# A change to a kernel

A Trainium2 kernel in raw Bass. Each change is traced through the code before it is run; then its result is given, and at the end why.

## The inputs

From the reference program:

~~~python
kernel_name = 'mk_adaln_ffn_d4_seqx_r4_4dc4d3'
~~~

The reference program's inputs, by name, type and shape:

~~~text
x: float32 [32, 64, 1024]
cond_512: float32 [32, 128]
L0_cond_weights: float32 [4, 64, 64, 3]
L0_cond_biases: float32 [4, 64]
L0_cond_mod_w: float32 [4, 64, 128]
L0_cond_mod_b: float32 [4, 64]
L0_ffn_weight: float32 [1024, 1024]
L0_ffn_bias: float32 [1024]
L1_cond_weights: float32 [4, 64, 64, 3]
L1_cond_biases: float32 [4, 64]
L1_cond_mod_w: float32 [4, 64, 128]
L1_cond_mod_b: float32 [4, 64]
L1_ffn_base_w: float32 [1024, 1024]
L1_ffn_base_b: float32 [1024]
L1_ffn_A: float32 [64, 1024]
L1_ffn_B: float32 [16, 1024, 64]
L1_ffn_router_w: float32 [16, 1024]
L2_cond_weights: float32 [4, 64, 64, 3]
L2_cond_biases: float32 [4, 64]
L2_cond_mod_w: float32 [4, 64, 128]
L2_cond_mod_b: float32 [4, 64]
L2_ffn_W_base: float32 [1024, 1024]
L2_ffn_b_base: float32 [1024]
L2_ffn_W_router: float32 [8, 1024]
L2_ffn_b_router: float32 [8]
L2_ffn_lora_A: float32 [8, 1024, 16]
L2_ffn_lora_B: float32 [8, 16, 1024]
L3_cond_weights: float32 [4, 64, 64, 3]
L3_cond_biases: float32 [4, 64]
L3_cond_mod_w: float32 [4, 64, 128]
L3_cond_mod_b: float32 [4, 64]
L3_ffn_U1: float32 [1024, 256]
L3_ffn_V1: float32 [256, 5504]
L3_ffn_U2: float32 [2752, 256]
L3_ffn_V2: float32 [256, 1024]
L3_ffn_b1: float32 [5504]
L3_ffn_b2: float32 [1024]
~~~

## The kernel

This version passes the check below. Parts that the changes do not touch are left out, as marked.

~~~python
import itertools
from contextlib import ExitStack
import numpy as np
import concourse.bass as bass
from concourse import mybir
F32 = mybir.dt.float32
F32R = mybir.dt.float32r
BF16 = mybir.dt.bfloat16
I32 = mybir.dt.int32
U32 = mybir.dt.uint32
ALU = mybir.AluOpType
ACT = mybir.ActivationFunctionType
AX_X = mybir.AxisListType.X
AX_XY = mybir.AxisListType.XY
RED = bass.bass_isa.ReduceOp
DEPTH = 4
P = 128
B = 32
C = 64
L = 1024
NP = B // 2
KB = L // P
HALF = 512
STYLE = 128
NCONV = 4
TAPS = 3
W_SCALE = 1.0 / float(np.sqrt(C * TAPS ** 2))
EPS = 1e-8
FP8_MAX = 448.0
R1, E1 = 64, 16
R2, E2 = 16, 8
RANK, INTER = 256, 2752
NIB = (INTER + P - 1) // P
LAST_I = INTER - (NIB - 1) * P
SMALL = {1: R1 + E1, 2: E2 + E2 * R2}
# ... lines 36 to 41 stand in the diff
        eng.wait_ge(sem, value)
class Steps:
    def __init__(self, sem):
        self.sem, self.n = sem, 0
    def __call__(self, eng, ins):
        self.n += 1
        ins.then_inc(self.sem, 1)
        eng.wait_ge(self.sem, self.n)
def pairs_of(t, h):
    return t.rearrange("p (n two) -> p two n", two=2)[:, h, :]
def outer(t, n):
    return t.unsqueeze(2).broadcast_to([t.shape[0], t.shape[1], n])
def outer2(t, m, n):
    return t.unsqueeze(2).unsqueeze(3).broadcast_to([t.shape[0], t.shape[1], m, n])
def by_planes(t):
    return t.rearrange("p (m s) -> p s m", s=2)
def in_planes(t):
    return t.rearrange("p (s m) -> p s m", s=2)
def over_pairs(eng, iteration):
    iteration(0, True, 3)
    with eng.Fori(1, NP - 3) as p:
        iteration(p, False, 3)
    for ahead in (2, 1, 0):
        iteration(NP - 1 - ahead, False, ahead)
def carry_over(g, dst, src, one):
    for _ in src.shape[2:]:
        one = one.unsqueeze(2)
    return g.tensor_tensor(dst, src, one.broadcast_to(src.shape), ALU.mult)
def take_edges(g, XE, p, row, one):
    planes = in_planes(row)
    carry_over(g, XE[:, bass.ds(p, 1), 0, 2:XW].rearrange("p a (m s) -> p (a s) m", s=2), planes[:, :, 0:4],
               one)
    return carry_over(g, XE[:, bass.ds(p, 1), 2, 0:XW - 2].rearrange("p a (m s) -> p (a s) m", s=2),
                      planes[:, :, HALF - 4:HALF], one)
class Constants:
    def __init__(self, tile):
        self.XE = tile("XE", [P, NP, 3, XW])
# ... lines 79 to 81 left out
        self.s_x, self.s_u, self.s_p, self.s_v = (tile(n, [P, DEPTH, B]) for n in ("s_x", "s_u", "s_p", "s_v"))
        self.a2e, self.be2e, self.a3e, self.be3e, self.dem3e = (
            tile(n, [P, DEPTH, B]) for n in ("a2e", "be2e", "a3e", "be3e", "dem3e"))
        self.in0, self.a1, self.be1 = (tile(n, [P, DEPTH, NP]) for n in ("in0", "a1", "be1"))
        self.edge2 = tile("edge2", [P, DEPTH, B, 2])
        self.Z = tile("Z", [P, DEPTH, TAPS, C])
        self.c_part = [tile("c_hi", [P, CW], F32R), tile("c_lo", [P, CW], F32R)]
        self.xin = tile("xin", [P, 2, HALF])
# ... lines 90 to 99 left out
def program(nc, d, xs):
    with ExitStack() as root:
# ... lines 102 to 107 left out
        ps = root.enter_context(nc.psum_tensor("ps", [P, 8, HALF], F32))
        K = Constants(lambda name, shape, dt=F32: root.enter_context(nc.sbuf_tensor(name, shape, dt)))
        packs = packed(xs[4])
        nbuf = 0
        for layer in range(DEPTH):
            with ExitStack() as keep:
                kept = {}
                def keep_sb(name, shape, dt):
                    kept[name] = keep.enter_context(nc.sbuf_tensor(f"{name}_{layer}", shape, dt))
                if layer == 0:
# ... lines 118 to 122 left out
                    keep_sb("xpl", [P, 2, HALF], F32)
# ... lines 124 to 127 left out
                if layer == 3:
                    keep_sb("pt_hi", [P, 2, B * C], F32R)
                    keep_sb("pt_lo", [P, 2, B * C], F32R)
# ... lines 131 to 143 left out
def prepare(nc, d, x_src, packs, K, kept, sem, steps, ps):
    with ExitStack() as ctx:
        def sb(name, shape, dt=F32):
            return ctx.enter_context(nc.sbuf_tensor("p_" + name, shape, dt))
        style = sb("style", [P, B])
# ... lines 149 to 154 left out
        S = sb("S", [P, DEPTH, NCONV, B])
        S2 = sb("S2", [P, DEPTH, NCONV, B])
        var = sb("var", [P, DEPTH, NCONV, B])
        std = sb("std", [P, DEPTH, NCONV, B])
        dem = sb("dem", [P, DEPTH, NCONV, B])
        tmp = sb("tmp", [P, DEPTH, NCONV, B])
# ... lines 161 to 175 left out
        lo, hi, both = slice(0, C), slice(C, P), slice(0, P)
# ... lines 177 to 180 left out
        def _(sp):
# ... lines 182 to 195 left out
            sp.dma_start(K.XE[:, :, 0, 2:XW], rows[:, :, 0:XW - 2]).then_inc(sem("l0_xe_loaded"), 16)
            sp.dma_start(K.XE[:, :, 2, 0:XW - 2], rows[:, :, L - XW + 2:L]).then_inc(sem("l0_xe_loaded"), 16)
# ... lines 198 to 208 left out
        def _(pe):
            pe.wait_ge(style_loaded, n_style)
            for l in range(DEPTH):
                for i in range(NCONV):
                    k = (l * NCONV + i) * B
                    last = nc.tensor.matmul(ps[:, 5, k:k + B], mod_w[:, l, i, :, :].rearrange("s h c -> s (h c)"),
                                            style[:, :], start=True, stop=True)
            last.then_inc(style_ps, 1)
            pe.wait_ge(c3_ready, 1)
            for l in range(DEPTH):
                for t in range(2):
                    k = (2 * l + t) % 4 * P
                    last = nc.tensor.transpose(ps[:, 7 if l < 2 else 4, k:k + P],
                                               c_full[:, l, C3 + t * P:C3 + (t + 1) * P], K.ident[:, :])
                if l % 2:
                    last.then_inc(c3t_ps, 1)
            pe.wait_ge(demod_in, 1)
            for l in range(DEPTH):
                for i in range(NCONV):
                    k = (l * NCONV + i) * B
                    last = nc.tensor.matmul(ps[:, 6, k:k + B], wsq[:, l, i, :, :].rearrange("p h c -> p (h c)"),
                                            S2[0:C, l, i, :], start=True, stop=True)
            last.then_inc(demod_ps, 1)
        @block.scalar
        def _(act):
# ... lines 234 to 241 left out
            def copy(dst, src):
                return nc.scalar.activation(dst, src, ACT.Copy)
# ... lines 244 to 260 left out
            for h, rows in enumerate((lo, hi)):
                for t in range(TAPS):
                    copy(sec(C1, t, rows, h * C, h * C + C), wT[rows, :, 0, t, :])
            for half in range(2):
                act.wait_ge(c3t_ps, half + 1)
                last = copy(c_full[:, 2 * half:2 * half + 2, CT:CT + 2 * P],
                            ps[:, 4 if half else 7, :].rearrange("p (l c) -> p l c", l=2))
            last.then_inc(act_built, 1)
# ... lines 269 to 273 left out
            nc.scalar.activation(K.c_part[0][:, :], c_full[:, 0, :], ACT.Copy).then_inc(hi0_ready, 1)
        @block.vector
        def _(dve):
            def step(ins):
                steps["dve"](dve, ins)
# ... lines 279 to 284 left out
            step(v.tensor_tensor(S[:, :, :, :].rearrange("p l i b -> p (l i) b"),
                                 ps[:, 5, :].rearrange("p (k b) -> p k b", b=B),
                                 outer(mod_b[:, :, :].rearrange("p l i -> p (l i)"), B), ALU.add))
# ... lines 288 to 297 left out
            def put(dst, *terms):
                if len(terms) == 1:
                    step(v.tensor_copy(dst, terms[0]))
                    return
                step(v.tensor_tensor(dst, terms[0], terms[1], ALU.add))
                for t in terms[2:]:
                    step(v.tensor_tensor(dst, dst, t, ALU.add))
# ... lines 305 to 310 left out
            for tap in range(-1, 2):
                for par in range(2):
                    put(sec(CU, tap + 1, both, par * C, par * C + C), *up(both, upn, par, tap))
                put(sec(UT, 0, lo, (2 - tap) * C, (3 - tap) * C), *up(lo, upt, 0, tap))
                put(sec(UT, 0, hi, (3 - tap) * C, (4 - tap) * C), *up(hi, upt, 1, tap))
# ... lines 316 to 325 left out
            def times_bias(dst, t, i, factor):
                step(v.scalar_tensor_tensor(dst, t, factor, outer(K.cbias[:, :, i], B), ALU.mult, ALU.mult))
# ... lines 328 to 330 left out
            step(v.tensor_tensor(K.s_u[:, :, :], dem[:, :, 0, :], dem[:, :, 1, :], ALU.mult))
# ... lines 332 to 335 left out
            for h in range(2):
                rows = slice(C * h, C * h + C)
                step(v.tensor_copy(K.in0[rows, :, :], halves(S[rows, :, 0, :])[:, :, h, :]))
                step(v.tensor_copy(K.a1[rows, :, :], halves(K.s_u[rows, :, :])[:, :, h, :]))
# ... lines 340 to 348 left out
            v.tensor_tensor(K.c_part[1][:, :], c_full[:, 0, :], K.c_part[0][:, :].bitcast(F32), ALU.subtract)
        @block.gpsimd
        def _(pool):
            def step(ins):
                steps["pool"](pool, ins)
# ... lines 354 to 361 left out
            def copy(dst, src):
                step(g.tensor_copy(dst, src))
            def add(dst, a, b):
                step(g.tensor_tensor(dst, a, b, ALU.add))
# ... lines 366 to 383 left out
def conv_phase(nc, layer, d, x_src, x_dst, pack, K, kept, sem, steps, ps):
    g0 = NP * layer
    n = layer + 1
    r0 = g0 - NP
    lay = f"l{layer}_"
    with_ffn = layer in (1, 2)
    with ExitStack() as ctx:
        def sb(name, shape, dt=F32):
            return ctx.enter_context(nc.sbuf_tensor(lay + name, shape, dt))
        def sb2(name, shape):
            return [sb(name + "_hi", shape, F32R), sb(name + "_lo", shape, F32R)]
        XE, ones, ident, c_part, c_raw, xin, Z = K.XE, K.ones, K.ident, K.c_part, K.c_raw, K.xin, K.Z[:, layer]
        s_x, s_u, s_p, s_v, a2e, be2e, a3e, be3e, dem3e, in0, a1, be1, edge2, cbias = (
            t[:, layer] for t in (K.s_x, K.s_u, K.s_p, K.s_v, K.a2e, K.be2e, K.a3e, K.be3e, K.dem3e, K.in0, K.a1,
                                  K.be1, K.edge2, K.cbias))
        EY = sb("EY", [P, 3, 2, B])
        Xs = sb2("x", [P, 2, HALF + 2])
        Us = sb2("u", [P, 2, HALF + 4])
        Zs = sb2("z", [P, 2, TAPS, C])
        As = sb2("a", [P, 2, 4 * C])
        Gs = sb2("g", [P, 2, HALF])
        if layer == 0:
# ... lines 406 to 409 left out
            qv = sb("qv", [P, HALF])
            qm = sb("qm", [P, HALF])
        else:
            stage = sb("stage", [P, SLOTS, KB * SMALL[2] if layer == 2 else L])
        if with_ffn:
            carrier = sb("carrier", [P, 3])
            bias = sb("bias", [P, L])
            wsp = sb2("w", [P, KB, L])
# ... lines 418 to 420 left out
        if layer == 3:
            u1sp = sb2("u1", [P, KB, RANK])
            pr = sb("pr", [P, RANK])
        if layer == 1:
            iota = sb("iota", [P, E1])
            top = sb("top", [P, 8])
            nmax = sb("nmax", [P, 1])
            ex = sb("ex", [P, E1])
            esum = sb("esum", [P, 1])
            prob = sb("prob", [P, E1])
            index = sb("index", [P, 8], U32)
            indexf = sb("indexf", [P, 2])
            den = sb("den", [P, 2])
            pick = sb("pick", [P, 2])
        if layer == 2:
            rank = sb("rank", [P, E2])
            router_bias = sb("router_bias", [P, E2])
            logit = sb("logit", [P, E2])
            cum = [sb(f"cum{i}", [P, 4 + E2]) for i in range(4)]
            sup = sb("sup", [P, E2])
            tau = sb("tau", [P, 4])
            gate = sb("gate", [P, E2])
            hg = sb("hg", [P, E2, R2])
            gsp = sb2("gt", [P, P])
            bsp = sb2("b", [P, L])
        with ExitStack() as early:
            def sb_early(name, shape, dt=F32):
# ... lines 448 to 467 stand in the diff
            m_dram = d["ffn1_m" if layer == 1 else "ffn2_m"].rearrange("(k p) o -> p k o", p=P)
            chunks.append((m_dram, msp, KB * SMALL[layer]))
            for k in range(KB):
                chunks.append((w_dram[k], [t[:, k, :] for t in wsp], L))
        if layer == 2:
            chunks.append((d["ffn2_b"], [t[:, :] for t in bsp], L))
        if layer == 3:
            u_dram = d["ffn3_u1"].rearrange("(a k p) o -> a p k o", p=P, a=2)
            for a in range(2):
                chunks.append((u_dram[a], [t[:, a * 4:a * 4 + 4, :] for t in u1sp], 4 * RANK))
        counts = (0, KB + 1, KB + 2, 2)
        ch0 = sum(counts[:layer])
        pool0 = sum(min(c, POOL_CHUNKS) for c in counts[:layer])
        w0_dram = d["ffn0_w"].rearrange("(k p) o -> k p o", p=P)
        def staged(k):
            src, dst, width = chunks[k]
            flat = stage[:, k % SLOTS, 0:width]
            if len(dst[0].shape) == 3:
                flat = flat.rearrange("p (k o) -> p k o", k=dst[0].shape[1])
            return flat
        def loads_of(k):
            return sum((c - k % SLOTS + SLOTS - 1) // SLOTS for c in counts[1:layer]) + k // SLOTS + 1
        def wait_lo(eng, k):
            if k < POOL_CHUNKS:
                eng.wait_ge(lo_by_pool, pool0 + k + 1)
            else:
# ... lines 494 to 500 left out
        g_done, gh_ready, gl_ready = sem("g_done"), sem("gh_ready"), sem("gl_ready")
# ... lines 502 to 529 left out
        def _(sp):
# ... lines 531 to 576 left out
            else:
                load_next(1, 2 * g0 + 2)
# ... lines 579 to 586 left out
            def iteration(p, first, ahead):
                if layer == 0:
                    if not first:
                        sp.wait_ge(side[2], p)
                    sp.dma_start(stage[:, 0, 0:HALF],
# ... lines 592 to 594 left out
                if ahead > 1 and layer == 0:
                    spread(p + 2, 2 * (g0 + p) + 4)
                    if ahead > 2:
                        load_natural(p + 3)
                elif ahead > 1:
                    load_next(p + 2, 2 * (g0 + p) + 4)
# ... lines 601 to 606 left out
            if layer == 2:
                sp.wait_ge(xl_ready, 2 * (g0 + NP))
# ... lines 609 to 613 left out
        def _(pe):
            def edges_u():
                pe.wait_ge(xe_ready, n)
                k = 0
                for t in range(TAPS):
                    for ws, ms in PASSES:
                        mm = nc.tensor.matmul(
                            ps[:, 3, 0:NP * 3 * UW].rearrange("p (n k) -> p n k", k=UW),
                            c_part[ws][:, C1 + t * P:C1 + (t + 1) * P],
                            XEs[ms][:, :, :, t:t + UW].rearrange("p n s k -> p (n s) k"),
                            start=(k == 0), stop=(k == 8))
                        k += 1
                mm.then_inc(e0_done, 1)
            def edges_p():
                pe.wait_ge(ue_ready, n)
                for h in range(2):
                    rows = slice(h * C, h * C + C)
                    k = 0
                    for t in range(TAPS):
                        for ws, ms in PASSES:
                            mm = nc.tensor.matmul(
                                ps[:, 5 + h, 0:NP * 3 * PW].rearrange("p (n k) -> p n k", k=PW),
                                c_part[ws][rows, CU + t * P:CU + (t + 1) * P], UEs[ms][rows, :, t:t + PW],
                                start=(k == 0), stop=(k == 8))
                            k += 1
                mm.then_inc(e1_done, 1)
            def edges_v():
                pe.wait_ge(pe_ready, n)
                for h in range(2):
                    k = 0
                    for t in range(2):
                        for ws, ms in PASSES:
                            mm = nc.tensor.matmul(
                                ps[:, 5 + h, 0:NP * 3 * PW].rearrange("p (n k) -> p n k", k=PW),
                                c_part[ws][:, C3 + t * P:C3 + (t + 1) * P],
                                PEs[ms][:, h, :].rearrange("p (n k) -> p n k", k=PW + 1)[:, :, t:t + PW],
                                start=(k == 0), stop=(k == 5))
                            k += 1
                mm.then_inc(e2_done, 1)
            def edges_y():
                pe.wait_ge(ve_ready, n)
                k = 0
                for t in range(4):
                    for ws, ms in PASSES:
                        moving = VEs[ms].rearrange("p (b s k) -> p s k b", s=3, k=9)[:, :, t:t + 3:2, :]
                        mm = nc.tensor.matmul(
                            ps[:, 7, 0:6 * B].rearrange("p (s m b) -> p s m b", s=3, m=2),
                            c_part[ws][:, C4 + t * P:C4 + (t + 1) * P], moving,
                            start=(k == 0), stop=(k == 11))
                        k += 1
                mm.then_inc(e3_done, 1)
            def conv0(p):
                for h in range(2):
                    pe.wait_ge(xl_ready, 2 * (g0 + p) + h + 1)
                    wait_pos(pe, gl_ready if h == 0 else ul_ready, 2 * (g0 + p))
                    k = 0
                    for t in range(2):
                        for ws, ms in PASSES:
                            mm = nc.tensor.matmul(ps[:, h, :], c_part[ws][:, B0 + t * P:B0 + (t + 1) * P],
                                                  Xs[ms][:, h, t:t + HALF], start=(k == 0), stop=(k == 5))
                            k += 1
                    mm.then_inc(c0_done, 1)
            def weights_a(p):
                pe.wait_ge(zl_ready, 2 * (g0 + p) + 2)
                wait_pos(pe, gl_ready, 2 * (g0 + p) - 1)
                k = 0
                for t in range(2):
                    for ws, ms in PASSES:
                        mm = nc.tensor.matmul(
                            ps[:, 2, :].rearrange("p (h k c) -> p h k c", h=2, c=C)[:, :, 1 - t:4 - t, :],
                            c_part[ws][:, CT + t * P:CT + (t + 1) * P], Zs[ms][:, :, :, :],
                            start=(k == 0), stop=(k == 5), skip_group_check=True)
                        k += 1
                mm.then_inc(a_done, 1)
            def weights_g(p):
                for h in range(2):
                    if h == 0:
                        pe.wait_ge(al_ready, 2 * (g0 + p) + 2)
                    else:
# ... lines 693 to 704 stand in the diff
                for h in range(2):
                    pe.wait_ge(gl_ready, 2 * (g0 + p) + h + 1)
                    pe.wait_ge(ul_ready, 2 * (g0 + p) + h + 1)
                    if h == 0:
                        wait_pos(pe, hh_ready, g0 + p)
                        wait_pos(pe, hl_ready, g0 + p)
                    k = 0
                    for q in range(-1, 3):
                        at = (4 - 2 * q) * C
                        for ws, ms in PASSES:
                            mm = nc.tensor.matmul(ps[:, 3 + h, :], Gs[ws][:, h, at:at + P],
                                                  Us[ms][:, h, 1 + q:1 + q + HALF], start=(k == 0), stop=(k == 11))
                            k += 1
                    mm.then_inc(m_done, 1)
            def transpose_h(p):
                for h in range(2):
                    pe.wait_ge(hs_patched, 2 * (g0 + p) + h + 1)
                    for k in range(4):
                        mm = nc.tensor.transpose(ps[:, 3 + h, k * P:(k + 1) * P],
                                                 hs[:, h, k * P:(k + 1) * P], ident[:, :])
                mm.then_inc(t_done, 1)
            def ffn(p):
                pe.wait_ge(hl_ready, g0 + p + 1)
                first = isinstance(p, int) and p == 0
                if with_ffn and not first:
                    pe.wait_ge(small_read, r0 + p)
# ... lines 731 to 735 left out
                for b in range(KB):
                    if first and layer == 3 and b % 4 == 0:
                        wait_lo(pe, b // 4)
                    if layer == 3:
                        for ws, ms in PASSES:
                            mm = nc.tensor.matmul(ps[:, 7, 0:RANK], hsp[ws][:, b, :], u1sp[ms][:, b, :],
                                                  start=(k == 0), stop=(k == 3 * KB - 1))
                            k += 1
                    else:
                        for ws, m in ((0, 2 * SMALL[layer]), (1, SMALL[layer])):
                            mm = nc.tensor.matmul(ps[:, 7, 0:m], hsp[ws][:, b, :], both_m[:, b, 0:m],
                                                  start=(k == 0), stop=(k == 2 * KB - 1), skip_group_check=True)
                            k += 1
                mm.then_inc(small_done, 1)
# ... lines 750 to 754 left out
                for b in range(KB):
# ... lines 756 to 761 left out
                    for ws, ms in PASSES:
                        for o in range(2):
                            mm = nc.tensor.matmul(ps[:, 5 + o, :], hsp[ws][:, b, :],
                                                  wsp[ms][:, b, o * HALF:(o + 1) * HALF],
                                                  start=(k == 0), stop=(layer == 1 and k == 3 * KB - 1))
                        k += 1
                if layer == 2:
# ... lines 769 to 771 left out
                    for k, (ws, ms) in enumerate(PASSES):
                        for o in range(2):
                            mm = nc.tensor.matmul(ps[:, 5 + o, :], gsp[ws][:, :],
                                                  bsp[ms][:, o * HALF:(o + 1) * HALF],
                                                  start=False, stop=(k == 2))
                mm.then_inc(ffn_done, 1)
            def transpose_p(p):
                pe.wait_ge(side[0], side0[0] + p + 1)
                for r in range(2):
                    mm = nc.tensor.transpose(ps[:, 7, (2 + r) * P:(3 + r) * P], pr[:, r * P:(r + 1) * P], ident[:, :])
                mm.then_inc(side[1], 1)
# ... lines 783 to 815 left out
            if layer == 3:
                transpose_p(NP - 1)
        @block.scalar
        def _(act):
            def column(t, p, h):
                return t[:, bass.ds(2 * p + h, 1)]
            def split_x(p):
                act.wait_ge(x_loaded, x0 + x_dmas * (p + 1))
                wait_pos(act, c0_done, 2 * (g0 + p))
                for h in range(2):
                    nc.scalar.activation(Xs[0][:, h, 1:HALF + 1], xin[:, h, :], ACT.Copy,
                                         scale=column(s_x, p, h)).then_inc(xh_ready, 1)
            def split_z(p):
                wait_pos(act, a_done, g0 + p)
                for h in range(2):
                    nc.scalar.activation(Zs[0][:, h, :, :], Z[:, :, :], ACT.Copy,
                                         scale=column(s_v, p, h)).then_inc(zh_ready, 1)
            def read_a(p):
                act.wait_ge(a_done, g0 + p + 1)
                for h in range(2):
                    nc.scalar.activation(As[0][:, h, :], ps[:, 2, h * 4 * C:(h + 1) * 4 * C], ACT.Copy,
                                         scale=column(s_p, p, h)).then_inc(ah_ready, 1)
            def read_u(p):
                for h in range(2):
                    act.wait_ge(c0_done, 2 * (g0 + p) + h + 1)
                    nc.scalar.activation(Us[0][:, h, 1:HALF + 1], ps[:, h, :], ACT.Copy).then_inc(uh_ready, 1)
# ... lines 842 to 849 stand in the diff
                    nc.scalar.activation(hs[:, h, :], ps[:, 3 + h, :], ACT.Identity,
                                         bias=EY[:, 1, 0, bass.ds(h * NP + p, 1)],
                                         scale=dem3e[:, bass.ds(h * NP + p, 1)]).then_inc(hs_ready, 1)
            def split_h(p):
                act.wait_ge(t_done, g0 + p + 1)
                if layer > 0:
                    dst = hsp[0][:, :, :]
                else:
                    dst = kept["H_all"][:, bass.ds(p, 1), :].rearrange("p a (k t) -> p (a k) t", k=KB)
                nc.scalar.activation(dst.rearrange("p k (h c) -> p h k c", h=2),
                                     ps[:, 3:5, :].rearrange("p h (k c) -> p h k c", c=C),
                                     ACT.Copy).then_inc(hh_ready, 1)
            def chunk(k):
                act.wait_ge(chunk_loaded[k % SLOTS], 16 * loads_of(k))
                nc.scalar.activation(chunks[k][1][0], staged(k), ACT.Copy).then_inc(chunk_hi, 1)
            def tail(p):
                if layer == 1:
                    act.wait_ge(side[0], side0[0] + p + 1)
                    nc.scalar.activation(ex[:, :], small[:, R1:R1 + E1], ACT.Exp, bias=nmax[:, :],
                                         accum_out=esum[:, :]).then_inc(side[1], 1)
                if layer == 2:
                    act.wait_ge(side[1], side0[1] + p + 1)
                    nc.scalar.activation(gsp[0][:, :], ps[:, 7, 3 * P:4 * P], ACT.Copy).then_inc(side[2], 1)
                if layer == 3:
                    act.wait_ge(small_done, r0 + p + 1)
                    nc.scalar.activation(pr[:, :], ps[:, 7, 0:RANK], ACT.Copy).then_inc(side[0], 1)
            def tail_p(p):
                act.wait_ge(side[1], side0[1] + p + 1)
                nc.scalar.activation(kept["pt_hi"][:, :, bass.ds(p * P, P)],
                                     ps[:, 7, 2 * P:4 * P].rearrange("p (r t) -> p r t", r=2),
                                     ACT.Copy).then_inc(side[2], 1)
            def next_weights():
                act.wait_ge(c_loaded, 16 * (layer + 1))
                act.wait_ge(g_done, 2 * (g0 + NP))
                nc.scalar.activation(c_part[0][:, :], c_raw[:, :], ACT.Copy).then_inc(chi_ready, 1)
# ... lines 885 to 896 left out
            def quantise(i):
                act.wait_ge(half_loaded, 16 * (i + 1))
                act.wait_ge(side[3], i + 1)
                nc.scalar.activation(qv[:, :], stage[:, 0, 0:HALF], ACT.Copy, scale=wr[:, :]).then_inc(side[2], 1)
# ... lines 901 to 946 left out
        def _(dve):
            def step(ins):
                steps["dve"](dve, ins)
            v = nc.vector
            lo, hi = slice(0, C), slice(C, P)
            def column(t, p, h):
                return t[:, bass.ds(2 * p + h, 1)]
            def split_x(p):
                for h in range(2):
                    dve.wait_ge(xh_ready, 2 * (g0 + p) + h + 1)
                    v.scalar_tensor_tensor(Xs[1][:, h, 1:HALF + 1], xin[:, h, :], column(s_x, p, h),
                                           Xs[0][:, h, 1:HALF + 1].bitcast(F32), ALU.mult,
                                           ALU.subtract).then_inc(xl_ready, 1)
            def split_z(p):
                for h in range(2):
                    dve.wait_ge(zh_ready, 2 * (g0 + p) + h + 1)
                    v.scalar_tensor_tensor(Zs[1][:, h, :, :].rearrange("p k c -> p (k c)"),
                                           Z[:, :, :].rearrange("p k c -> p (k c)"), column(s_v, p, h),
                                           Zs[0][:, h, :, :].rearrange("p k c -> p (k c)").bitcast(F32), ALU.mult,
                                           ALU.subtract).then_inc(zl_ready, 1)
            def read_a(p):
                dve.wait_ge(ah_ready, 2 * (g0 + p) + 2)
                for h in range(2):
                    v.scalar_tensor_tensor(As[1][:, h, :], ps[:, 2, h * 4 * C:(h + 1) * 4 * C], column(s_p, p, h),
                                           As[0][:, h, :].bitcast(F32), ALU.mult, ALU.subtract).then_inc(al_ready, 1)
            def read_u(p):
                for h in range(2):
                    dve.wait_ge(uh_ready, 2 * (g0 + p) + h + 1)
                    v.tensor_tensor(Us[1][:, h, 1:HALF + 1], ps[:, h, :], Us[0][:, h, 1:HALF + 1].bitcast(F32),
# ... lines 976 to 984 stand in the diff
                    parts = [hsp[i][:, :, :].rearrange("p k (h c) -> p k h c", h=2) for i in range(2)]
                    v.tensor_tensor(parts[1], ps[:, 3:5, :].rearrange("p h (k c) -> p k h c", c=C),
                                    parts[0].bitcast(F32), ALU.subtract).then_inc(hl_ready, 1)
                else:
                    dve.wait_ge(hs_patched, 2 * (g0 + p) + 2)
                    v.tensor_reduce(kept["hmax"][:, bass.ds(p, 1)], hs[:, :, :], AX_XY, ALU.max,
                                    apply_absolute_value=True).then_inc(hl_ready, 1)
            def next_weights():
                dve.wait_ge(chi_ready, layer + 1)
                v.tensor_tensor(c_part[1][:, :], c_raw[:, :], c_part[0][:, :].bitcast(F32),
                                ALU.subtract).then_inc(clo_ready, 1)
            todo = iter(range(POOL_CHUNKS, len(chunks)))
            def some_chunks(count):
                for k in itertools.islice(todo, count):
                    dve.wait_ge(chunk_hi, ch0 + k + 1)
                    v.tensor_tensor(chunks[k][1][1], staged(k), chunks[k][1][0].bitcast(F32),
                                    ALU.subtract).then_inc(lo_by_dve, 1)
            def parts_of(f, t, out):
                step(v.tensor_copy(t[0], f))
                v.tensor_tensor(t[1], f, t[0].bitcast(F32), ALU.subtract).then_inc(out, 1)
            def edges_x():
                if layer == 0:
                    dve.wait_ge(xe_loaded, 32)
                step(v.tensor_tensor(xe_f[:, :, :, :].rearrange("p n s k -> p n (s k)"),
                                     XE[:, :, :, :].rearrange("p n s k -> p n (s k)"), outer(in0, 3 * XW), ALU.mult))
                parts_of(xe_f[:, :, :, :], [t[:, :, :, :] for t in XEs], xe_ready)
            def edges_u():
                dve.wait_ge(e0_done, n)
                step(v.tensor_tensor(ue_f[:, :, :], ps[:, 3, 0:NP * 3 * UW].rearrange("p (n k) -> p n k", n=NP),
                                     outer(a1, 3 * UW), ALU.mult))
                step(v.tensor_tensor(ue_f[:, :, :], ue_f[:, :, :], outer(be1, 3 * UW), ALU.add))
                step(v.memset(ue_f[:, :, 0:3 * UW:3 * UW - 1], 0.0))
                parts_of(ue_f[:, :, :].rearrange("p n (s k) -> p (n s) k", s=3), [t[:, :, :] for t in UEs], ue_ready)
            def edges_p():
                dve.wait_ge(e1_done, n)
                for rows, at in ((lo, 0), (hi, 1)):
                    for h in range(2):
                        own = slice(h * NP, (h + 1) * NP)
                        f = pe_f[rows, h * 3 * NP:(h + 1) * 3 * NP, at:at + PW]
# ... lines 1024 to 1028 left out
                step(v.tensor_tensor(windows[lo, :, 0, 0], windows[lo, :, 0, 0], edge2[lo, :, 0], ALU.subtract))
                step(v.tensor_tensor(windows[hi, :, 2, PW], windows[hi, :, 2, PW], edge2[hi, :, 1], ALU.subtract))
# ... lines 1031 to 1033 left out
            def edges_v():
# ... lines 1035 to 1041 left out
                parts_of(ve_f[:, :, :].rearrange("p b k -> p (b k)"), VEs, ve_ready)
            def edges_y():
                dve.wait_ge(e3_done, n)
                flat = EY[:, :, :, :].rearrange("p s m b -> p (s m) b")
                step(v.tensor_tensor(flat, ps[:, 7, 0:6 * B].rearrange("p (k b) -> p k b", k=6),
                                     dem3e.unsqueeze(1).broadcast_to([P, 6, B]), ALU.mult))
# ... lines 1048 to 1062 left out
            def tail(p):
# ... lines 1064 to 1095 left out
                if layer == 2:
# ... lines 1097 to 1117 left out
                    link(14, v.tensor_scalar(gate[:, :], logit[:, :], tau[:, 3:4], 0.0,
                                             ALU.subtract, ALU.max))
# ... lines 1120 to 1123 left out
                    v.tensor_tensor(gsp[1][:, :], ps[:, 7, 3 * P:4 * P], gsp[0][:, :].bitcast(F32),
                                    ALU.subtract).then_inc(side[3], 1)
# ... lines 1126 to 1132 left out
            def tail_p(p):
                dve.wait_ge(side[2], side0[2] + p + 1)
                cols = bass.ds(p * P, P)
                v.tensor_tensor(kept["pt_lo"][:, :, cols],
                                ps[:, 7, 2 * P:4 * P].rearrange("p (r t) -> p r t", r=2),
                                kept["pt_hi"][:, :, cols].bitcast(F32), ALU.subtract).then_inc(side[3], 1)
# ... lines 1139 to 1143 left out
            def quantise(i):
# ... lines 1145 to 1153 left out
                dst = kept["wq"][:, :, :].rearrange("p k (o m) -> p (k o) m", o=2)[:, bass.ds(i, 1), :]
                v.tensor_tensor(dst.rearrange("p a m -> p (a m)"), qv[:, :], qm[:, :],
                                ALU.subtract).then_inc(side[3], 1)
# ... lines 1157 to 1186 left out
                    read_a(p + 1)
                    split_x(p + 1)
                if ahead > 1:
                    split_z(p + 2)
                if layer == 3:
                    tail_p(p - 1)
                if layer == 0:
                    quantise(p - 1)
                if ahead:
                    read_u(p + 1)
                split_h(p)
                if ahead:
                    read_g(p + 1)
                elif with_ffn:
                    next_weights()
                if layer > 0:
                    tail(p)
            over_pairs(dve, iteration)
            if layer == 0:
                quantise(NP - 1)
            if layer == 3:
                tail_p(NP - 1)
        @block.gpsimd
        def _(pool):
            def step(ins):
                steps["pool"](pool, ins)
# ... lines 1213 to 1218 stand in the diff
                if t is Us[1]:
                    last.then_inc(zeros_ready, 1)
                    pool.wait_ge(zeros_ready, 2 * layer + 1)
                else:
                    step(last)
            step(g.memset(pe_f[:, :, :], 0.0))
            step(g.memset(ve_f[:, :, :], 0.0))
            g.memset(EY[:, :, :, :], 0.0).then_inc(zeros_ready, 1)
            if layer == 0:
                def planes(p):
                    pool.wait_ge(xnat_loaded, 16 * (p + 1))
                    wait_pos(pool, x_loaded, x_dmas * p)
                    carry_over(g, xpl[:, :, :], by_planes(xnat[:, :]), ones[:, :]).then_inc(xpl_ready, 1)
                planes(1)
            def chunk(k):
                pool.wait_ge(chunk_hi, ch0 + k + 1)
                g.tensor_tensor(chunks[k][1][1], staged(k), chunks[k][1][0].bitcast(F32),
                                ALU.subtract).then_inc(lo_by_pool, 1)
            if with_ffn:
                pool.wait_ge(bias_loaded, 16 * n)
                step(g.tensor_copy(in_planes(bias[:, :]), by_planes(bias_n[:, :])))
            for k in range(min(POOL_CHUNKS, len(chunks))):
                chunk(k)
            pool.wait_ge(ey_ready, n)
            def patch(p):
                for h in range(2):
                    pool.wait_ge(hs_ready, 2 * (g0 + p) + h + 1)
                    carry_over(g, hs[:, h, :].rearrange("p (a b) -> p a b", b=2)[:, 0:HALF // 2:HALF // 2 - 1, :],
# ... lines 1247 to 1262 left out
def fp8_ffn(nc, d, x_src, x_dst, K, kept, sem, steps, ps):
    H_all, wq, hmax, w_inv = (kept[n] for n in ("H_all", "wq", "hmax", "w_inv"))
    with ExitStack() as ctx:
# ... lines 1266 to 1331 left out
        def _(act):
            act.wait_ge(sem("c_loaded"), 16)
            nc.scalar.activation(K.c_part[0][:, :], K.c_raw[:, :], ACT.Copy).then_inc(sem("chi_ready"), 1)
            act.wait_ge(inv_ready, 1)
            def body(p, s, first):
                if not first:
                    act.wait_ge(quant_ready, p - 1)
                nc.scalar.activation(value[:, s, :].unsqueeze(1), H_all[:, bass.ds(p, 1), :], ACT.Copy,
                                     scale=inv[:, 1:2]).then_inc(value_ready, 1)
            turns(act, body)
        @block.vector
        def _(dve):
# ... lines 1344 to 1346 left out
            v.tensor_tensor(K.c_part[1][:, :], K.c_raw[:, :], K.c_part[0][:, :].bitcast(F32),
                            ALU.subtract).then_inc(sem("clo_ready"), 1)
# ... lines 1349 to 1353 left out
            def quantise(p, s, first):
# ... lines 1355 to 1365 left out
                v.tensor_tensor(quant[:, s, :, :].rearrange("p k t -> p (k t)"), value[:, s, :],
                                magic[:, s, :], ALU.subtract).then_inc(quant_ready, 1)
# ... lines 1368 to 1391 left out
        def _(pe):
            def body(p, s, first):
# ... lines 1394 to 1396 left out
                for k in range(KB):
                    for o in range(2):
                        mm = nc.tensor.matmul(ps[:, 2 * s + o, :], quant[:, s, k, :],
                                              wq[:, k, o * HALF:(o + 1) * HALF],
                                              start=(k == 0), stop=(k == KB - 1))
                mm.then_inc(mm_done, 1)
            turns(pe, body)
def expert_delta(nc, d, x_src, x_dst, K, kept, sem, steps, ps):
    comb, res = kept["comb"], kept["res"]
    with ExitStack() as ctx:
# ... lines 1407 to 1416 left out
        (b_hi, b_lo, g_ready, t_done, gh_ready, gl_ready, mm_done, xo_ready, edges_taken) = (
            sem("e_" + s) for s in ("b_hi", "b_lo", "g_ready", "t_done", "gh_ready", "gl_ready",
# ... lines 1419 to 1446 left out
        def _(pe):
            def transposes(p, s, first):
                pe.wait_ge(g_ready, p + 1)
                if not (isinstance(p, int) and p == 0):
                    pe.wait_ge(gl_ready, p)
# ... lines 1452 to 1456 left out
            def product(p, s, first):
                pe.wait_ge(gl_ready, p + 1)
# ... lines 1459 to 1461 left out
                for k in range(KB):
                    for ws, ms in PASSES:
                        for o in range(2):
                            mm = nc.tensor.matmul(ps[:, 2 + 2 * s + o, :], gsp[ws][:, s, k, :],
                                                  bsp[ms][:, k, o * HALF:(o + 1) * HALF],
                                                  start=(n == 0), stop=(n == 3 * KB - 1))
                        n += 1
                mm.then_inc(mm_done, 1)
# ... lines 1470 to 1484 left out
        def _(act):
            def hi(p, s, first):
# ... lines 1487 to 1489 left out
                nc.scalar.activation(gsp[0][:, s, :, :], ps[:, 0:2, :].rearrange("p c (k t) -> p (c k) t", t=P),
                                     ACT.Copy).then_inc(gh_ready, 1)
            hi(0, 0, True)
            for k in range(KB):
                act.wait_ge(loaded[k % 2], 16 * (k // 2 + 1))
                nc.scalar.activation(bsp[0][:, k, :], stage[:, k % 2, :], ACT.Copy).then_inc(b_hi, 1)
# ... lines 1496 to 1500 left out
        def _(dve):
# ... lines 1502 to 1508 left out
            def lo(p, s):
                dve.wait_ge(gh_ready, p + 1)
                v.tensor_tensor(gsp[1][:, s, :, :], ps[:, 0:2, :].rearrange("p c (k t) -> p (c k) t", t=P),
                                gsp[0][:, s, :, :].bitcast(F32), ALU.subtract).then_inc(gl_ready, 1)
# ... lines 1513 to 1525 left out
            for k in range(KB):
                dve.wait_ge(b_hi, k + 1)
                v.tensor_tensor(bsp[1][:, k, :], stage[:, k % 2, :], bsp[0][:, k, :].bitcast(F32),
                                ALU.subtract).then_inc(b_lo, 1)
# ... lines 1530 to 1554 left out
def gated_ffn(nc, d, x_src, x_dst, kept, sem, steps, ps):
    pt = [kept["pt_hi"], kept["pt_lo"]]
    T = B * C // 2
    NT = T // P
    with ExitStack() as ctx:
# ... lines 1560 to 1570 left out
        gate = sb("gate", [P, 2, HALF])
        prod = sb("prod", [P, 2, HALF])
        asp = [sb("a_hi", [P, 2, HALF], F32R), sb("a_lo", [P, 2, HALF], F32R)]
# ... lines 1574 to 1629 left out
        def _(pe):
            for half in range(2):
                def gate_up(n, s, g, short):
# ... lines 1633 to 1637 left out
                    cols = slice(half * T + g * HALF, half * T + (g + 1) * HALF)
                    for gu in range(2):
                        k = 0
                        for r in range(2):
                            for ws, ms in PASSES:
                                mm = nc.tensor.matmul(ps[0:m, 2 * g + gu, :], v1sp[ws][:, s, r, gu, 0:m],
                                                      pt[ms][:, r, cols], start=(k == 0), stop=(k == 5))
                                k += 1
                    mm.then_inc(gu_done, 1)
                def project(i, n, s, g, short):
# ... lines 1648 to 1652 left out
                    for r in range(2):
                        for k, (ws, ms) in enumerate(PASSES):
                            mm = nc.tensor.matmul(ps[:, 4 + 2 * g + r, :],
                                                  u2sp[ws][0:m, s, r * P:(r + 1) * P],
                                                  asp[ms][0:m, g, :], start=(start and k == 0),
                                                  stop=(short and k == 2))
                    mm.then_inc(z_done, 1)
# ... lines 1660 to 1674 left out
                for t in range(NT):
# ... lines 1676 to 1679 left out
                    for r in range(2):
                        for ws, ms in PASSES:
                            for o in range(2):
                                mm = nc.tensor.matmul(ps[:, 2 * s + o, :], zsp[ws][:, r, t * P:(t + 1) * P],
                                                      v2sp[ms][:, r, o * HALF:(o + 1) * HALF],
                                                      start=(k == 0), stop=(k == 5))
                            k += 1
                    mm.then_inc(o_done, 1)
        @block.scalar
        def _(act):
            def split_v1(n, s, short):
# ... lines 1691 to 1694 left out
                nc.scalar.activation(v1sp[0][:, s, :, :, 0:m].rearrange("p r g i -> p (r g) i"),
                                     v1[:, s, :, :, 0:m].rearrange("p r g i -> p (r g) i"),
                                     ACT.Copy).then_inc(w_hi, 1)
            def split_u2(n, s, short):
# ... lines 1699 to 1701 left out
                nc.scalar.activation(u2sp[0][0:m, s, :], u2[0:m, s, :], ACT.Copy).then_inc(w_hi, 1)
# ... lines 1703 to 1706 left out
            def act_hi(n, g, m):
# ... lines 1708 to 1710 left out
                nc.scalar.activation(asp[0][0:m, g, :], prod[0:m, g, :], ACT.Copy).then_inc(ah_ready, 1)
            act.wait_ge(const_loaded, 48)
            nc.scalar.activation(v2sp[0][:, :, :], v2[:, :, :], ACT.Copy).then_inc(v2_hi, 1)
            for half in range(2):
# ... lines 1715 to 1728 left out
                for g in range(2):
# ... lines 1730 to 1732 left out
                    nc.scalar.activation(zsp[0][:, :, g * HALF:(g + 1) * HALF], ps[:, 4 + 2 * g:6 + 2 * g, :],
                                         ACT.Copy).then_inc(zh_ready, 1)
        @block.vector
        def _(dve):
            v = nc.vector
            dve.wait_ge(v2_hi, 1)
            v.tensor_tensor(v2sp[1][:, :, :], v2[:, :, :], v2sp[0][:, :, :].bitcast(F32),
                            ALU.subtract).then_inc(v2_lo, 1)
            def split_v1(n, s, short):
                m = rows_of(short)
                dve.wait_ge(w_hi, 2 * n + 1)
                v.tensor_tensor(v1sp[1][:, s, :, :, 0:m].rearrange("p r g i -> p (r g) i"),
                                v1[:, s, :, :, 0:m].rearrange("p r g i -> p (r g) i"),
                                v1sp[0][:, s, :, :, 0:m].rearrange("p r g i -> p (r g) i").bitcast(F32),
                                ALU.subtract).then_inc(w_lo, 1)
            def split_u2(n, s, short):
                m = rows_of(short)
                dve.wait_ge(w_hi, 2 * n + 2)
                v.tensor_tensor(u2sp[1][0:m, s, :], u2[0:m, s, :], u2sp[0][0:m, s, :].bitcast(F32),
                                ALU.subtract).then_inc(w_lo, 1)
# ... lines 1753 to 1758 left out
            for half in range(2):
# ... lines 1760 to 1771 left out
                for g in range(2):
                    dve.wait_ge(zh_ready, 2 * half + g + 1)
                    v.tensor_tensor(zsp[1][:, :, g * HALF:(g + 1) * HALF], ps[:, 4 + 2 * g:6 + 2 * g, :],
                                    zsp[0][:, :, g * HALF:(g + 1) * HALF].bitcast(F32),
                                    ALU.subtract).then_inc(zl_ready, 1)
# ... lines 1777 to 1787 left out
        def _(pool):
# ... lines 1789 to 1791 left out
            for half in range(2):
                def body(i, n, s, first, short):
                    m = rows_of(short)
                    for g in range(2):
                        pool.wait_ge(ah_ready, 2 * n + g + 1)
                        nc.gpsimd.tensor_tensor(asp[1][0:m, g, :], prod[0:m, g, :],
                                                asp[0][0:m, g, :].bitcast(F32),
                                                ALU.subtract).then_inc(al_ready, 1)
# ... lines 1800 to 1804 left out
def layouts(x):
    def f(a):
        return np.ascontiguousarray(a)
    out = {"x": f(x["x"].reshape(B * C, L)), "style": f(x["cond_512"].T), "ident": np.eye(P, dtype=np.float32),
# ... lines 1809 to 1820 left out
    out["ffn0_w_halves"] = f(w0.reshape(KB, P, 2, HALF).transpose(0, 2, 1, 3).reshape(2 * KB * P, HALF))
# ... lines 1822 to 1840 left out
def kernel(**inputs):
# ... lines 1842 to 1850 left out
    for i in range(n_buf - 1):
        xs.append(nc.dram_tensor(f"x_{i + 1}", (B * C, L), F32, kind="Internal").ap())
    xs.append(nc.dram_tensor("out", (B * C, L), F32, kind="ExternalOutput").ap())
    program(nc, d, xs)
    r = run_bass_kernel_spmd(nc, [arrays], core_ids=[0])
    return r.results[0]["out"].reshape(B, C, L)
~~~

## The check

Each version is built for the chip and then run in the instruction-level simulator with its race detector on. The run must end, and the outputs must be finite and agree with the reference within bounds. A version can fail by a data race, a semaphore race, a deadlock, NaN or inf, wrong values, a read of memory that it has not written, or a refusal by the build. The simulator fills memory that was never written with NaN and refuses most reads of bytes that still belong to an earlier tile.

## Change 1, to the kernel above

~~~diff
--- before.py
+++ after.py
@@ -36,6 +36,7 @@
 PASSES = ((0, 0), (0, 1), (1, 0))
 B0, C1, CU, C3, C4, UT, CT = 0, 2 * P, 5 * P, 8 * P, 10 * P, 14 * P, 17 * P
 CW = 19 * P
+TAPS7 = 7 * C
 XW, UW, PW = 10, 8, 6
 def wait_pos(eng, sem, value):
     if not isinstance(value, int) or value > 0:
@@ -448,20 +449,24 @@
                 return early.enter_context(nc.sbuf_tensor(lay + name, shape, dt))
             def sb2_early(name, shape):
                 return [sb_early(name + "_hi", shape, F32R), sb_early(name + "_lo", shape, F32R)]
+            XEs = sb2_early("xe", [P, NP, 3, XW])
+            UEs = sb2_early("ue", [P, NP * 3, UW])
             xe_f = sb_early("xe_f", [P, NP, 3, XW])
             ue_f = sb_early("ue_f", [P, NP, 3 * UW])
             pe_f = sb_early("pe_f", [P, B * 3, PW + 1])
             ve_f = sb_early("ve_f", [P, B, 27])
             bias_n = sb_early("bias_n", [P, L]) if with_ffn else None
-            XEs = sb2_early("xe", [P, NP, 3, XW])
-            UEs = sb2_early("ue", [P, NP * 3, UW])
             PEs = sb2_early("pe", [P, 2, NP * 3 * (PW + 1)])
-        VEs = [t[:, :, :].rearrange("p h m -> p (h m)")[:, 0:B * 27] for t in Gs]
         hs = sb("hs", [P, 2, HALF])
         if layer > 0:
             hsp = sb2("h", [P, KB, P])
+            VEs = [t[:, :, :].rearrange("p k m -> p (k m)")[:, 0:B * 27] for t in hsp]
+        else:
+            VEs = [t[:, :] for t in sb2("ve", [P, B * 27])]
         if with_ffn:
             xr = sb("xr", [P, L])
+        def tap_rooms(part, h):
+            return Gs[part][0:C, h, C:HALF], Gs[part][C:P, h, 0:TAPS7]
         chunks = []
         if with_ffn:
             w_dram = d["ffn1_w" if layer == 1 else "ffn2_w"].rearrange("(k p) o -> k p o", p=P)
@@ -693,12 +698,11 @@
                         pe.wait_ge(ul_ready, 2 * (g0 + p) + 1)
                     bank = 2 if h == 0 else 0
                     k = 0
-                    for e in range(-2, 3):
-                        at = (2 - e) * C
+                    for b in range(4):
                         for ws, ms in PASSES:
-                            mm = nc.tensor.matmul(ps[:, bank, at:at + 4 * C],
-                                                  c_part[ws][:, UT + at:UT + at + P], As[ms][:, h, :],
-                                                  start=(k == 0), stop=(k == 14), skip_group_check=True)
+                            mm = nc.tensor.matmul(ps[0:C, bank, b * C:(b + 4) * C],
+                                                  c_part[ws][:, UT + (b + 1) * C:UT + (b + 2) * C], As[ms][:, h, :],
+                                                  start=(k == 0), stop=(k == 11), skip_group_check=True)
                             k += 1
                     mm.then_inc(g_done, 1)
             def main(p):
@@ -842,8 +846,9 @@
             def read_g(p):
                 for h in range(2):
                     act.wait_ge(g_done, 2 * (g0 + p) + h + 1)
-                    nc.scalar.activation(Gs[0][:, h, :], ps[:, 2 if h == 0 else 0, :], ACT.Copy,
-                                         scale=column(s_u, p, h)).then_inc(gh_ready, 1)
+                    for dst in tap_rooms(0, h):
+                        nc.scalar.activation(dst, ps[0:C, 2 if h == 0 else 0, 0:TAPS7], ACT.Copy,
+                                             scale=column(s_u, p, h)[0:C]).then_inc(gh_ready, 1)
             def read_h(p):
                 for h in range(2):
                     act.wait_ge(m_done, 2 * (g0 + p) + h + 1)
@@ -976,9 +981,12 @@
                                     ALU.subtract).then_inc(ul_ready, 1)
             def read_g(p):
                 for h in range(2):
-                    dve.wait_ge(gh_ready, 2 * (g0 + p) + h + 1)
-                    v.scalar_tensor_tensor(Gs[1][:, h, :], ps[:, 2 if h == 0 else 0, :], column(s_u, p, h),
-                                           Gs[0][:, h, :].bitcast(F32), ALU.mult, ALU.subtract).then_inc(gl_ready, 1)
+                    for i, dst in enumerate(tap_rooms(1, h)):
+                        dve.wait_ge(gh_ready, 4 * (g0 + p) + 2 * h + i + 1)
+                        last = v.scalar_tensor_tensor(dst, ps[0:C, 2 if h == 0 else 0, 0:TAPS7],
+                                                      column(s_u, p, h)[0:C], tap_rooms(0, h)[0].bitcast(F32),
+                                                      ALU.mult, ALU.subtract)
+                    last.then_inc(gl_ready, 1)
             def split_h(p):
                 dve.wait_ge(hh_ready, g0 + p + 1)
                 if layer > 0:
@@ -1213,6 +1221,9 @@
             g = nc.gpsimd
             for t in Xs:
                 step(g.memset(t[:, :, 0:HALF + 2:HALF + 1].bitcast(F32), 0.0))
+            for t in Gs:
+                step(g.memset(t[0:C, :, 0:C].bitcast(F32), 0.0))
+                step(g.memset(t[C:P, :, TAPS7:HALF].bitcast(F32), 0.0))
             for t in Us:
                 step(g.memset(t[:, :, 0:1].bitcast(F32), 0.0))
                 last = g.memset(t[:, :, HALF + 1:HALF + 4].bitcast(F32), 0.0)
~~~

### Trace

1. Hunks in order.
 - `TAPS7 = 7*C` = 448.
 - `XEs` and `UEs` move to the front of the early stack. `VEs` leaves `Gs` for `hsp` (layers 1-3) or a new `ve` pair (layer 0). `tap_rooms` names `Gs[0:64, h, 64:512]` and `Gs[64:128, h, 0:448]`.
 - `weights_g`: 12 matmuls with M=64 instead of 15 with M=128, into bank 2 or 0, partitions 0-63.
 - ACT `read_g`: two activations per h, so four `gh_ready` increments per pair.
 - DVE `read_g`: two instructions per h, with one `gl_ready` increment.
 - Pool: four memsets on the `Gs` borders.

2. Early stack, bytes per partition: XEs 0-3840, UEs 3840-6912, xe_f to 8832, ue_f to 10368, pe_f to 13056, ve_f to 16512, then bias_n (layers 1, 2), then PEs. Once `early` closes, hs takes 0-4096, h_hi 4096-8192, h_lo 8192-12288 and xr 12288-16384. VEs needs 32*27 = 864 of 1024 elements, so it fits. In layer 0 the ve pair covers 4096-11008. The later stack stays below the early peak (21888 or 25984), so space does not grow there.

3. Does a DVE write to VEs hit live early data? It overlaps UEs, xe_f, ue_f and part of pe_f. PE reads of XEs and UEs end before `e0_done` and `e1_done`, which DVE waits for in `edges_u` and `edges_p`. xe_f, ue_f and pe_f are read before `xe_ready`, `ue_ready` and `pe_ready`, and PE returns e0, e1 and e2 after those. `ve_f`, the source, starts at 13056, above the last VEs byte (11648). PEs lies higher. The reordering serves exactly this.

4. Can `split_h(0)` overwrite VEs in `hsp` too early? ACT waits `t_done`. PE's transposes wait `hs_patched`, and Pool patches only after `pool.wait_ge(ey_ready, n)`. DVE produces EY after `dve.wait_ge(e3_done, n)`, when PE has finished with VEs. Ordered.

5. xr at 12288-16384 now lies over pe_f and ve_f, where it formerly covered bias_n and XEs. The waits before the xr load are among the lines left out, so this stays undecided.

6. Are the `weights_g` values right? `put(sec(UT, ...))` fills lo rows in blocks 1-3 and hi rows in blocks 2-4; blocks 0 and 5 are taken as zero. The old lo output took block at/C at column `at`, so its nonzero part covered 64..511. The old hi output took block at/C+1 at `at`, covering 0..447. The new output takes block b+1 at b*64, b = 0..3, covering 0..447: the old hi result, and the old lo result shifted by 64. Rooms C:512 on lo and 0:448 on hi restore both.

7. Accumulation: k runs 0..11, and stop is k==11. The first matmul clears bank × quadrants 0 and 1 and writes columns 0..255. Later ones add where the bit is set and overwrite where it is clear, as the Trainium skill's PSUM page states. The last block writes 192..447; the readers take 0:448. Nothing unwritten is read.

8. Operands: an M=64 output into `ps[0:C]`, start partition 0. ACT and DVE read from partition 0 and write from partition 0 or 64, with 64 partitions. In DVE's form one tensor input is PSUM, and the SBUF tensor and scalar both start at 0. `column(s_u,p,h)[0:C]` serves both halves; `wsq ... "p h c -> p (h c)"` shows the h duplication by channel, although the lines that fill it are not printed.

9. Zero borders: `Gs[0:64,:,0:64]` and `Gs[64:128,:,448:512]` are memset, each with `step`, before the Us[1] memset raises `zeros_ready` to 2*layer+1. The rooms never touch those columns. Consumers of Us's own border need that same count; their wait lines are left out. VEs no longer uses Gs, so edge work does not spoil these zeros.

10. Counts: p=0, layer 0: ACT raises gh_ready to 1, 2 (h=0), then 3, 4. DVE waits 4*0+2h+i+1 = 1, 2, 3, 4. p=5: 21..24. Layer 3, last pair, g0+p=63: 253..256. All match. `gl_ready` still gains two per pair, so the waits in main, conv0 and weights_a hold. Every `gh_ready` increment comes from ACT in queue order. No deadlock or semaphore race.

11. Is DVE's lo read of `Gs[0]` data-safe? i=0 and i=1 both read room 0, written by the first activation (count 2h+1). PE's stationary reads of room 1 follow gl_ready, after DVE waited for count 2h+2. Bytes are ordered.

12. Do the PSUM accesses stay apart? For h=0, ACT issues activation A0 reading `ps[0:C, 2, 0:448]`, increments to 1, and then A1 reads the same region. DVE's first instruction waits only for 1, then reads `ps[0:C, 2, 0:448]`. Nothing orders it against A1: A1 waits for nothing from DVE, and DVE waits for count 2 only before its second instruction. The two reads run together on bank 2, quadrants 0 and 1. For h=1, bank 0 has the same overlap with counts 3 and 4. Formerly one activation per bank completed before DVE's read.

13. Does a read against a read matter? The Trainium skill's PSUM page says ScalarE-read with VectorE-read on one bank × quadrant raises PSUM_COLLISION and readers get wrong data. The printed code respects this elsewhere: `read_a` has two activations on bank 2, and DVE waits `2 * (g0 + p) + 2`, both, before its first read. `read_u` waits per h because its banks 0 and 1 differ. The new `read_g` breaks that pattern.

14. Weighing: values, counts, space and aliasing hold as far as printed. The unseen xr load is a lesser risk. The overlap in step 12 arises at the first pair of layer 0, since A1 follows A0 directly and DVE is released by A0. The forecast is a PSUM bank conflict between ACT and DVE reads in `read_g`. The doubt is whether the detector reports two reads.

Verdict before the run: it fails with a data race (chance of passing: 27 in 100).

### Result

The version failed with a data race.

~~~text
PsumBankConflict: PSUM bank conflict (core 0): DVE READ(ps) and the earlier Activation READ(ps) both use PSUM bank 2, partitions 0-31, and nothing orders them: the earlier instruction is Activation instruction #53 and engine DVE is only synchronized with Activation instructions through #52.
Prior Instruction I-991 : ACT Activation out=[dt.float32r@l0_g_hi_set+65536:[[1024, 64], [1, 448]]] in=[dt.float32@ps_set+1024:[[4096, 64], [1, 448]], 0, dt.float32@s_u_set:[[128, 64], [1, 1]], 0] func=ActivationFunctionType.Copy  update:S[gh_ready]++1
Current Instruction I-1241 : DVE TensorScalarPtr wait:S[gh_ready]>=1 out=[dt.float32r@l0_g_lo_set+64:[[1024, 64], [1, 448]]] in=[dt.float32@ps_set+1024:[[4096, 64], [1, 448]], dt.float32@s_u_set:[[128, 64], [1, 1]], dt.float32@l0_g_hi_set+64:[[1024, 64], [1, 448]]] op0=AluOpType.mult reverse0=False op1=AluOpType.subtract reverse1=False apply_transpose=False is_tensor_scalar_addr=False is_scalar_tensor_tensor=True is_tensor_tensor_scan=False negate_second_output=False 
~~~

## Trying a fix

Step 12 found this fault: Activation I-991 and DVE I-1241 both read `ps` bank 2, and `gh_ready` >= 1 orders DVE only through Activation #52, not #53. The repair makes DVE's first read wait for both increments of its h.

~~~diff
--- before.py
+++ after.py
@@ -982,6 +982,6 @@
             def read_g(p):
                 for h in range(2):
-                    for i, dst in enumerate(tap_rooms(1, h)):
-                        dve.wait_ge(gh_ready, 4 * (g0 + p) + 2 * h + i + 1)
+                    dve.wait_ge(gh_ready, 4 * (g0 + p) + 2 * h + 2)
+                    for dst in tap_rooms(1, h):
                         last = v.scalar_tensor_tensor(dst, ps[0:C, 2 if h == 0 else 0, 0:TAPS7],
                                                       column(s_u, p, h)[0:C], tap_rooms(0, h)[0].bitcast(F32),
~~~

DVE now waits for counts 2 and 4 in the first pair, 22 and 24 at p=5, and 254 and 256 in the last. Both activations on a bank thus finish before either DVE read of it. ACT's h=1 work uses bank 0, apart from DVE's h=0 reads in bank 2. No deadlock arises, because neither activation waits for DVE's `read_g` of that half. The left-out waits before the `xr` load, now over `pe_f` and `ve_f`, remain the main risk; a pass is likelier than not. Chance of passing: 80 in 100.

The patched version passed the check.

The run confirms that waiting for both increments of each `h` removes the conflict, and no second fault showed; the patched version was not run on a chip. The patch cures the fault. It gives up only the overlap of DVE's first read with the second activation on the same bank, which was the hazard itself, and keeps the change whole. The pass also bears on the `xr` load, whose left-out waits the forecast could only name as a risk.

## Why change 1 failed

The deciding rule comes from the Trainium skill's PSUM page: two engines on one bank × quadrant must be ordered, reads against reads included. Before the change, one activation per bank raised `gh_ready`, so DVE's matching wait covered every ACT read of that bank in that `read_g` call. By that page, an actual overlap on a chip raises `PSUM_COLLISION` and mostly returns wrong data to the readers; the failing version permits that overlap.

The trace in hindsight. The forecast before the first run was right. Steps 12 and 13 decided it, and both hold. The recount agrees: counts 21 to 24 at pair 5 and 253 to 256 at the last pair, early peaks 21888 and 25984 bytes. Step 14's doubt, whether the detector reports two reads, is settled: it does. Step 5 (the waits before the `xr` load), part of step 8 (the `wsq` duplication) and part of step 9 (consumers' waits on `zeros_ready`) rested on left-out lines. The patched version keeps all of these and passed, so the check found no fault in them.

To carry over. When one PSUM read on an engine is split into several that each raise a semaphore, order each of them against every access of another engine to the same bank × quadrant, even an access that only reads and needs only the first one's output. Making the other engine's first access wait for the last split read of that bank × quadrant is one way to do so.
